# A change to a kernel

A Trainium2 kernel in raw Bass. Each change is traced through the code before it is run; then its result is given, and at the end why.

## The inputs

From the reference program:

~~~python
kernel_name = 'mk_cond_seq_d2_seqx_r4_2e5cb8'
~~~

The reference program's inputs, by name, type and shape:

~~~text
x: float32 [2, 1024, 256]
cond_2048: float32 [2, 512]
mask_BxS_ff1: float32 [2, 1024]
mask_BxSx1_fk1: float32 [2, 1024, 1]
L0_cond_norm_w: float32 [256]
L0_cond_norm_b: float32 [256]
L0_cond_q_w: float32 [256, 256]
L0_cond_q_b: float32 [256]
L0_cond_k_w: float32 [256, 256]
L0_cond_k_b: float32 [256]
L0_cond_v_w: float32 [256, 256]
L0_cond_v_b: float32 [256]
L0_cond_emb_w: float32 [512, 512]
L0_cond_emb_b: float32 [512]
L0_cond_sb_norm_w: float32 [256]
L0_cond_sb_norm_b: float32 [256]
L0_cond_out_w: float32 [256, 256]
L0_cond_out_b: float32 [256]
L1_cond_ln_w: float32 [256]
L1_cond_ln_b: float32 [256]
L1_cond_Wq: float32 [256, 256]
L1_cond_bq: float32 [256]
L1_cond_Wk: float32 [256, 256]
L1_cond_bk: float32 [256]
L1_cond_Wv: float32 [256, 256]
L1_cond_bv: float32 [256]
L1_cond_W_emb: float32 [512, 512]
L1_cond_b_emb: float32 [512]
L1_cond_ln2_w: float32 [256]
L1_cond_ln2_b: float32 [256]
L1_cond_W_out: float32 [256, 256]
L1_cond_b_out: float32 [256]
~~~

## The kernel

This version passes the check below. Parts that the changes do not touch are left out, as marked.

~~~python
from contextlib import ExitStack
import numpy as np
import concourse.bass as bass
from concourse import mybir
def two_layer_conditioned_attention(
    nc: bass.Bass,
    x, cond, mask0, mask1,
    norm_w, norm_b, q_w, q_b, k_w, k_b, v_w, v_b, emb_w, emb_b, sb_norm_w, sb_norm_b, out_w, out_b,
    ln_w, ln_b, Wq, bq, Wk, bk, Wv, bv, W_emb, b_emb, ln2_w, ln2_b, W_out, b_out,
    out,
):
    F32, BF16 = mybir.dt.float32, mybir.dt.bfloat16
    ALU, ACT, AX = mybir.AluOpType, mybir.ActivationFunctionType, mybir.AxisListType
    B, T, D = x.shape
    P = 128
    NT = T // P
    KC = D // P
    HALF = 512
    NH = T // HALF
    H0, H1 = 16, 8
    DH0, DH1 = D // H0, D // H1
    GH = 4
    GC = GH * DH0
    HG = H0 // GH
    G = B * HG
    E = cond.shape[1]
# ... lines 27 to 32 stand in the diff
    ROW_MASK = len(Q_PART) * DH0
    ROW_MAX = ROW_MASK + PARTS
    ROWS = ROW_MAX + PARTS
    SLOTS = 3
    UNITS = GH * NT
    MAXES = UNITS * NH
    names = ["norm_w", "norm_b", "qk_b", "mask0",
             "sb_w", "sb_b", "emb_b0", "ln_w", "ln_b", "bk", "ln2_w", "ln2_b", "emb_b1", "cond", "mask1"]
    sizes = [KC, KC, HG, B * NT, KC, KC, 2 * KC, KC, KC, KC, KC, KC, 2 * KC, B * EC, B * NT]
    COL = dict(zip(names, np.concatenate([[0], np.cumsum(sizes)[:-1]]).astype(int).tolist()))
    NV, NV0 = sum(sizes), COL["sb_w"]
    LN_STEPS = 2 * NT + 1
    TURN = (NT // 4) * KC
    RING = 4
    UNITS_A = HG * NH + NT // 2
# ... lines 48 to 59 left out
    with ctx:
        def sb(name, shape, dt=F32):
            return ctx.enter_context(nc.sbuf_tensor(name, shape, dt))
        def sem(name):
            return ctx.enter_context(nc.semaphore(name))
        xs = sb("xs", [P, B * NT, D])
        work = sb("work", [P, 8192])
        parts = sb("parts", [P, G, PARTS, T], BF16)
        qs = sb("qs", [P, SLOTS, GH, T], BF16)
        ks = sb("ks", [P, SLOTS, GH, T], BF16)
# ... lines 70 to 73 left out
        bias_rows = sb("bias_rows", [P, 5, D])
        wo0 = sb("wo0", [P, KC, D])
        ident = sb("ident", [P, P])
        blocks = sb("blocks", [P, P])
        vecs = sb("vecs", [NV0, P])
        vecs2 = sb("vecs2", [NV - NV0, P])
        cols = sb("cols", [P, NV])
        mrow = sb("mrow", [B * NT, P])
        mrest = sb("mrest", [B * NT, 2, P])
        mparts = sb("mparts", [B * NT, PARTS, P], BF16)
# ... lines 84 to 88 left out
        halfmax = sb("halfmax", [P, UNITS, NH])
        negmax = sb("negmax", [P, UNITS])
        crest = sb("crest", [UNITS, 1, P])
        cparts = sb("cparts", [UNITS, PARTS, P], BF16)
# ... lines 93 to 100 stand in the diff
        rksum = sb("rksum", [P, B, KC])
        qmax = sb("qmax", [P, B, NT, H1, 1])
        qsum = sb("qsum", [P, B, NT, H1, 1])
        rqsum = sb("rqsum", [P, B, NT, H1, 1])
# ... lines 105 to 107 left out
        def by_tile(flat):
            return flat.rearrange("p (t d) -> p t d", d=D)
        def by_channel(flat):
            return flat.rearrange("p (k n) -> p k n", k=KC)
        TD = NT * D
        late = parts[:, :].rearrange("p g r n -> p (g r n)").bitcast(F32)
        w1 = late[:, 0:4 * KC * D].rearrange("p (w k c) -> p w k c", w=4, k=KC)
        embw = late[:, 2 * TD:4 * TD].rearrange("p (l e c) -> p l e c", l=2, e=EC)
        v_flat = v_all[:, :].rearrange("p g t c -> p (g t c)")
        zs_in = [by_tile(work[:, 0:TD]), by_tile(work[:, TD:2 * TD])]
        hT = [by_channel(work[:, 2 * TD:3 * TD]), by_channel(work[:, 3 * TD:4 * TD])]
        zs = [by_tile(late[:, TD:2 * TD]), zs_in[1]]
        kE = [by_channel(late[:, 2 * TD:3 * TD]), by_channel(floats(ks[:, 0]))]
        kN = [by_tile(late[:, 3 * TD:4 * TD]), by_tile(floats(ks[:, 1]))]
        v1 = [by_tile(late[:, 4 * TD:5 * TD]), by_tile(v_flat[:, 0:TD])]
        q1 = [by_tile(late[:, 5 * TD:6 * TD]), by_tile(v_flat[:, TD:2 * TD])]
        qT = [by_channel(work[:, 0:TD]), by_channel(floats(qs[:, 0]))]
        mrows1 = floats(ks[:, 2])
        prob = work[:, :].rearrange("p (u j n) -> p u j n", u=2, j=GH)
        early = y_all[:, :].rearrange("p g t c -> p (g t c)")
        wqk = early[:, 0:KC * HG * P].rearrange("p (k g c) -> p k g c", k=KC, g=HG)
        wv0 = early[:, 1024:1024 + KC * D].rearrange("p (k c) -> p k c", k=KC)
        rest = early[:, 1536:2560].rearrange("p (u n) -> p u n", n=HALF)
        vtmp = early[:, 2560:3584].rearrange("p (u n) -> p u n", n=2 * D)
        bank = [ctx.enter_context(nc.psum_tensor(f"bank{i}", [P, 2 * HALF], F32)) for i in range(4)]
        B8 = [bank[i // 2][:, (i % 2) * HALF:(i % 2 + 1) * HALF] for i in range(8)]
        sT = bank[0:2]
        sN = B8[4:6]
        acc = bank[3]
        vec_in, vec2_in, w_in, wv_in, wo_in, mask_in = sem("vec_in"), sem("vec2_in"), sem("w_in"), sem("wv_in"), sem("wo_in"), sem("mask_in")
        x_in = [sem(f"x{b}_in") for b in range(B)]
        mask_out, parts_out, stack_in, cmax_out, cmax_in, late_in, stored = sem("mask_out"), sem("parts_out"), sem("stack_in"), sem("cmax_out"), sem("cmax_in"), sem("late_in"), sem("stored")
        ident_ready, ones_ready, krows_ready, qrows_ready, blocks_ready = sem("ident_ready"), sem("ones_ready"), sem("krows_ready"), sem("qrows_ready"), sem("blocks_ready")
        vecT_ready, cols_ready, msplit_step, mparts_ready = sem("vecT_ready"), sem("cols_ready"), sem("msplit_step"), sem("mparts_ready")
        ln_step, var_ready, std_ready, z_ready = sem("ln_step"), sem("var_ready"), sem("std_ready"), sem("z_ready")
        turn_ready, turn_read = sem("turn_ready"), sem("turn_read")
        pj_ready, pj_read = sem("pj_ready"), sem("pj_read")
        part1_ready, part2_ready, part3_ready = sem("part1_ready"), sem("part2_ready"), sem("part3_ready")
        v_ready = sem("v_ready")
        biased = sem("biased")
        sN_ready, sN_read = sem("sN_ready"), sem("sN_read")
        neg_ready, csplit_step, cparts_ready = sem("neg_ready"), sem("csplit_step"), sem("cparts_ready")
        sT_ready, exp_done, vs_ready, pv_done = sem("sT_ready"), sem("exp_done"), sem("vs_ready"), sem("pv_done")
        yT_ready, rden_ready = sem("yT_ready"), sem("rden_ready")
        scond_ready, emb_ready, mod_step, mod_ready, mrows_in, mrows_ready = sem("scond_ready"), sem("emb_ready"), sem("mod_step"), sem("mod_ready"), sem("mrows_in"), sem("mrows_ready")
        kmax_ready, kexp_ready, rk_ready, rq_ready = sem("kmax_ready"), sem("kexp_ready"), sem("rk_ready"), sem("rq_ready")
        v1_ready, q_step, qsub_ready, qexp_ready = sem("v1_ready"), sem("q_step"), sem("qsub_ready"), sem("qexp_ready")
        mask_rows = nc.dram_tensor("mask_rows", [PARTS, B, T], BF16, kind="Internal").ap()
        part_rows = nc.dram_tensor("part_rows", [G, P, PARTS, T], BF16, kind="Internal").ap()
        max_rows = nc.dram_tensor("max_rows", [PARTS, GH, T], BF16, kind="Internal").ap()
        block = ctx.enter_context(nc.Block())
        def tiles(ap):
            return ap.rearrange("b (t p) d -> p (b t) d", p=P)
        AHEAD = UNITS // NH
# ... lines 162 to 167 stand in the diff
                y_at = min(len(units), RING_UNITS // 3)
                units[y_at:y_at] = [("y", -1, n) for n in range(NH)]
            if with_max:
                units += [("max", 2, m) for m in range(4 if more else 0)] + [("neg", 1, 0)] + [("max", 2, m) for m in range(4, AHEAD if more else 0)]
            i, plan = 0, []
            for kind, dg, m in units:
                plan.append((i if with_max else RING_UNITS // 3 + i, kind, dg, m))
                i += 2 if kind == "neg" else 1
            return plan
        def ring_start(g):
            head = MAXES + 2 + AHEAD
            if isinstance(g, int):
                per = [RING_UNITS - NH] + [RING_UNITS] * (G - 3) + [RING_UNITS - AHEAD] + [NH]
                return head + sum(per[:g])
            return g * RING_UNITS + (head - NH)
        STACKS = 2 * len(Q_PART) + 1
        @block.sync
        def _(sp):
            sp.dma_start(xs[:, 0:NT, :], tiles(x)[:, 0:NT, :]).then_inc(x_in[0], 16)
            def rows(name, src, n, first=False):
                dst, at, done = (vecs, COL[name], vec_in) if first else (vecs2, COL[name] - NV0, vec2_in)
                sp.dma_start(dst[at:at + n, :], src.rearrange("(r p) -> r p", p=P)).then_inc(done, 16)
            rows("norm_w", norm_w, KC, True)
            rows("norm_b", norm_b, KC, True)
            for side, src in enumerate((q_b, k_b)):
                sp.dma_start(vecs[COL["qk_b"]:COL["qk_b"] + HG, side * GC:(side + 1) * GC],
                             src.rearrange("(g c) -> g c", c=GC)).then_inc(vec_in, 16)
            rows("mask0", mask0.rearrange("b t -> (b t)"), B * NT, True)
            for kc in range(KC):
                for side, src in enumerate((q_w, k_w)):
                    sp.dma_start(wqk[:, kc, :, side * GC:(side + 1) * GC],
                                 src[kc * P:(kc + 1) * P, :].rearrange("p (g c) -> p g c", c=GC)).then_inc(w_in, 16)
# ... lines 200 to 209 left out
            sp.dma_start(wo0[:, :, :], out_w.rearrange("(k p) c -> p k c", p=P)).then_inc(wo_in, 16)
            sp.wait_ge(mparts_ready, 1)
            sp.dma_start(mask_rows.rearrange("r b (t p) -> (b t) r p", p=P), mparts[:, :, :]).then_inc(mask_out, 16)
            def stack(g, slot):
                for side, (dst, order) in enumerate(((qs, Q_PART), (ks, K_PART))):
                    for r, part in enumerate(order):
                        sp.dma_start(dst[r * DH0:(r + 1) * DH0, slot, :, :],
                                     part_rows[g, side * GC:(side + 1) * GC, part, :].rearrange("(j p) n -> p j n", p=DH0)).then_inc(stack_in, 16)
                sp.dma_start(ks[ROW_MASK:ROW_MAX, slot, :, :],
                             mask_rows[:, g // HG, :].unsqueeze(1).to_broadcast([PARTS, GH, T])).then_inc(stack_in, 16)
            def load_max(g, slot):
                sp.wait_ge(cparts_ready, g + 1)
                sp.dma_start(max_rows.rearrange("r j (t p) -> (j t) r p", p=P), cparts[:, :, :]).then_inc(cmax_out, 16)
                sp.wait_ge(cmax_out, (g + 1) * 16)
                sp.dma_start(qs[ROW_MAX:ROWS, slot, :, :], max_rows).then_inc(cmax_in, 16)
            sp.wait_ge(mask_out, 16)
            sp.wait_ge(krows_ready, 1)
            sp.wait_ge(qrows_ready, 1)
            for g in range(HG):
                sp.wait_ge(part3_ready, (g + 1) * NH)
                sp.dma_start(part_rows[g], parts[:, g]).then_inc(parts_out, 16)
                if g < 2:
                    sp.wait_ge(parts_out, 16 * (g + 1))
                    stack(g, g)
                    sp.wait_ge(stack_in, (g + 1) * 16 * STACKS)
            for g in range(HG, G):
                sp.wait_ge(part3_ready, (g + 1) * NH)
                sp.dma_start(part_rows[g], parts[:, g]).then_inc(parts_out, 16)
            sp.wait_ge(parts_out, 16 * G)
            for i, src in enumerate((emb_w, W_emb)):
                sp.dma_start(embw[:, i], src.rearrange("(e p) c -> p e c", p=P)).then_inc(late_in, 16)
            for i, src in enumerate((Wq, Wk, Wv, W_out)):
                sp.dma_start(w1[:, i], src.rearrange("(k p) c -> p k c", p=P)).then_inc(late_in, 16)
            load_max(0, 0)
            def serve(g, refill):
                if refill:
                    sp.wait_ge(stack_in, (g + 2) * (16 * STACKS))
                    sp.wait_ge(sT_ready, g * UNITS + 4)
                    stack(g + 2, sp.snap((g + 2) % SLOTS))
                load_max(g + 1, sp.snap((g + 1) % SLOTS) if refill else (g + 1) % SLOTS)
            with sp.Fori(0, G - 2) as g:
                serve(g, True)
            sp.wait_ge(sT_ready, (G - 2) * UNITS + 4)
            sp.dma_start(mrows1, mask1.rearrange("b t o -> (b t o)").partition_broadcast(P)).then_inc(mrows_in, 16)
            serve(G - 2, False)
            for b in range(B):
                for half in range(2):
                    sp.wait_ge(pj_read, RING + stage_start("out1", b) + (half + 1) * NT // 4)
                    at = b * NT + half * NT // 2
                    sp.dma_start(tiles(out)[:, at:at + NT // 2, :], xs[:, at:at + NT // 2, :]).then_inc(stored, 16)
            sp.wait_ge(stored, 2 * B * 16)
        @block.gpsimd
        def _(pool):
            pool.memset(ident[:, :], 0.0).then_inc(ident_ready, 1)
            pool.wait_ge(ident_ready, 1)
# ... lines 265 to 271 stand in the diff
            pool.wait_ge(blocks_ready, 1)
            for j in range(P // DH1):
                pool.wait_ge(blocks_ready, 1 + j)
                pool.memset(blocks[j * DH1:(j + 1) * DH1, j * DH1:(j + 1) * DH1], 1.0).then_inc(blocks_ready, 1)
            pool.wait_ge(blocks_ready, 1 + P // DH1)
            with pool.Fori(0, B) as b:
                for u in range(HG * NH):
                    hg, n = u // NH, u % NH
                    pool.wait_ge(part2_ready, b * (HG * NH) + u + 1)
                    pool.tensor_tensor(parts[:, b * HG + hg, 2, n * HALF:(n + 1) * HALF], rest[:, u % 2, :],
                                       parts[:, b * HG + hg, 1, n * HALF:(n + 1) * HALF], op=ALU.subtract).then_inc(part3_ready, 1)
            pool.wait_ge(wv_in, 16 * 6)
            pool.wait_ge(z_ready, B * NT)
            for b in range(B):
                pool.tensor_tensor(xs[:, b * NT:(b + 1) * NT, :], xs[:, b * NT:(b + 1) * NT, :],
                                   bias_rows[:, 1:2, :].to_broadcast([P, NT, D]), op=ALU.add).then_inc(biased, 1)
# ... lines 288 to 291 left out
            pool.wait_ge(v_ready, B * NT)
# ... lines 293 to 296 left out
            for b in range(B):
                pool.wait_ge(z_ready, (LN["in1", b] + 1) * NT)
                pool.tensor_tensor(xs[:, b * NT:(b + 1) * NT, :], xs[:, b * NT:(b + 1) * NT, :],
                                   bias_rows[:, 4:5, :].to_broadcast([P, NT, D]), op=ALU.add).then_inc(biased, 1)
        @block.scalar
        def _(act):
# ... lines 303 to 305 left out
            def scaled(kind, b, A, Bc, func):
                for i in range(TURN):
                    q, kc = i // KC, i % KC
                    act.wait_ge(turn_ready, TURN_NO[kind, b] * TURN + i + 1)
                    act.activation(hT[b][:, kc, q * HALF:(q + 1) * HALF], B8[i], func, scale=A(kc), bias=Bc(kc)).then_inc(turn_read, 1)
# ... lines 311 to 314 left out
            for b in range(B):
# ... lines 316 to 318 left out
                for u in range(HG * NH):
                    hg, n = u // NH, u % NH
                    dst = parts[:, b * HG + hg, :, n * HALF:(n + 1) * HALF]
                    act.wait_ge(pj_ready, b * UNITS_A + u + 1)
                    act.activation(dst[:, 0, :], B8[4 + u % 4], ACT.Identity, bias=col("qk_b", hg)).then_inc(part1_ready, 1)
                    act.wait_ge(pj_read, RING + b * UNITS_A + u + 1)
                    act.activation(dst[:, 1, :], rest[:, u % 2, :], ACT.Copy).then_inc(part2_ready, 1)
                for i in range(NT):
                    act.wait_ge(pj_read, RING + b * UNITS_A + HG * NH + i // 2 + 1)
                    act.activation(v_all[:, b * HG:(b + 1) * HG, i, :], vtmp[:, i // 2 % 2, i % 2 * D:(i % 2 + 1) * D].rearrange("p (g c) -> p g c", g=HG),
                                   ACT.Copy, scale=col("mask0", b * NT + i)).then_inc(v_ready, 1)
            act.wait_ge(cols_ready, 2)
            act.activation(scond[:, :, :], cols[:, COL["cond"]:COL["cond"] + B * EC], ACT.Silu).then_inc(scond_ready, 1)
            def attend(g, first=False, last_group=False):
                for u in range(UNITS):
# ... lines 334 to 342 left out
                    if u == 2 * GH and last_group:
                        deviations("mid0", 0)
# ... lines 345 to 347 left out
            act.wait_ge(part3_ready, G * NH)
            attend(0, True)
            with act.Fori(1, G - 1) as g:
# ... lines 351 to 361 stand in the diff
                scaled("in1", b, lambda kc: col("ln_w", kc), lambda kc: col("ln_b", kc), ACT.Identity)
            for b in range(B):
                for kc in range(KC):
                    act.wait_ge(kmax_ready, b * KC + kc + 1)
                    act.activation(kE[b][:, kc, :], kE[b][:, kc, :], ACT.Exp, bias=kmax[:, b, kc:kc + 1], accum_out=ksum[:, b, kc:kc + 1]).then_inc(kexp_ready, 1)
            for b in range(B):
# ... lines 368 to 371 left out
                for i in range(TURN):
                    act.wait_ge(turn_ready, TURN_NO["kT", b] * TURN + i + 1)
                    act.activation(kN[b][:, 2 * i:2 * i + 2, :].rearrange("p t d -> p (t d)"), B8[i], ACT.Copy).then_inc(turn_read, 1)
                for i in range(NT):
                    act.wait_ge(pj_read, RING + stage_start("values", b) + i // 2 + 1)
                    act.activation(v1[b][:, i, :], v1[b][:, i, :], ACT.Copy, scale=col("mask1", b * NT + i)).then_inc(v1_ready, 1)
                for i in range(TURN):
                    n, kc = i // KC, i % KC
                    act.wait_ge(turn_ready, TURN_NO["qT", b] * TURN + i + 1)
                    act.activation(qT[b][:, kc, n * HALF:(n + 1) * HALF], B8[i], ACT.Copy).then_inc(turn_read, 1)
# ... lines 382 to 388 stand in the diff
                k = TURN_NO[kind, b]
                if k > 0:
                    pe.wait_ge(turn_read, (k - 1) * TURN + i + 1)
                return B8[i]
            def ln_transposes(kind, b, z):
                for i in range(TURN):
                    q, kc = i // KC, i % KC
                    o = turn_bank(kind, b, i)
                    if kc == 0:
                        pe.wait_ge(z_ready, LN[kind, b] * NT + 4 * q + 4)
                    for t in range(4):
                        last = pe.transpose(o[:, t * P:(t + 1) * P], z[:, 4 * q + t, kc * P:(kc + 1) * P], ident[:, :])
                    last.then_inc(turn_ready, 1)
                pe.wait_ge(turn_read, (TURN_NO[kind, b] + 1) * TURN)
            def product(unit, pieces):
                pe.wait_ge(pj_read, unit + 1)
                for terms in pieces:
                    for i, (o, l, r) in enumerate(terms):
                        last = pe.matmul(o, l, r, start=(i == 0), stop=(i == len(terms) - 1))
                last.then_inc(pj_ready, 1)
# ... lines 409 to 436 stand in the diff
                    pe.matmul(o, qs[0:ROW_MAX, slot, j, qt * P:(qt + 1) * P], ks[0:ROW_MAX, slot, j, n * HALF:(n + 1) * HALF],
                              start=True, stop=True).then_inc(sN_ready, 1)
                elif kind == "y":
                    pe.wait_ge(yT_ready, g + 1)
                    for t in range(4):
                        last = pe.transpose(o[:, t * P:(t + 1) * P], yT[:, (4 * m + t) * P:(4 * m + t + 1) * P], ident[:, :])
                    last.then_inc(sN_ready, 1)
                else:
                    pe.wait_ge(neg_ready, g + 1)
                    pe.transpose(o[0:UNITS, 0:P], negmax[:, :], ident[:, :]).then_inc(sN_ready, 2)
            def values(g, c, n):
                if n == 0:
                    pe.wait_ge(exp_done, g * UNITS + (c + 1) * GH)
# ... lines 450 to 456 stand in the diff
                    last = pe.matmul(acc[32 * j:32 * j + 32, n * HALF:(n + 1) * HALF], vs[:, c, j, :], prob[:, c % 2, j, n * HALF:(n + 1) * HALF],
                                     start=(c == 0), stop=(c == NT - 1), skip_group_check=True)
                if n == NH - 1:
                    last.then_inc(pv_done, 1)
            def attend(g, slots, first=False, last_group=False, more=True):
                at = ring_start(g)
                plan = ring_plan(not first, not last_group, more)
                pe.wait_ge(cmax_in, (g + 1) * 16)
                if not last_group:
                    pe.wait_ge(stack_in, (g + 2) * (16 * STACKS))
                turn = done = 0
                def turns(k):
                    nonlocal turn, done
                    turn += k
                    while done < len(plan) and plan[done][0] * TURNS < turn * RING_UNITS:
                        i, kind, dg, m = plan[done]
                        if kind == "max" and dg == 2 and m == 0:
                            pe.wait_ge(stack_in, (g + 3) * (16 * STACKS))
                        fill(kind, g + dg, m, slots[max(dg, 0)], at, m if last_group else i)
                        done += 1
                for c in range(NT):
                    for j in range(GH):
# ... lines 479 to 481 left out
                        for n in range(NH):
                            last = pe.matmul(sT[u % 2][:, n * HALF:(n + 1) * HALF], ks[0:ROWS, slots[0], j, c * P:(c + 1) * P],
                                             qs[0:ROWS, slots[0], j, n * HALF:(n + 1) * HALF], start=True, stop=True)
                            if n == NH - 1:
                                last.then_inc(sT_ready, 1)
# ... lines 487 to 492 left out
                            turns(VALUES_TURNS // 2)
                            values(g - 1, NT - 1, j - 1)
                            turns(VALUES_TURNS // 2)
# ... lines 496 to 519 stand in the diff
            attend(G - 2, ((G - 2) % SLOTS, (G - 1) % SLOTS, 0), more=False)
            attend(G - 1, ((G - 1) % SLOTS, 0, 0), last_group=True)
            for n in range(NH):
                values(G - 1, NT - 1, n)
            pe.wait_ge(exp_done, G * UNITS)
            for m in range(NH):
                fill("y", G - 1, m, 0, ring_start(G), m)
            pe.wait_ge(wo_in, 16)
            pe.wait_ge(sN_read, ring_start(G) + NH)
            def ring(at, i):
                return B8[4 + (at + i) % RING]
            def stage(name, b, w):
                at = stage_start(name, b)
                for s in range(NT // 2):
                    product(at + s, rows_times(b, w, s, ring(at, s)))
            for b in range(B):
                ln_transposes("mid0", b, zs[b])
                stage("out0", b, wo0)
            for b in range(B):
                ln_transposes("in1", b, zs[b])
                at = stage_start("keys", b)
                for u in range(KC * NH):
                    kc, n = u // NH, u % NH
                    product(at + u, [[(ring(at, u), w1[:, 1, i, kc * P:(kc + 1) * P], hT[b][:, i, n * HALF:(n + 1) * HALF]) for i in range(KC)]])
            for b in range(B):
                stage("queries", b, w1[:, 0])
            for b in range(B):
                for i in range(TURN):
# ... lines 548 to 550 left out
                    for t in range(2):
                        for kc in range(KC):
                            last = pe.transpose(o[:, (t * KC + kc) * P:(t * KC + kc + 1) * P],
                                                kE[b][:, kc, (2 * i + t) * P:(2 * i + t + 1) * P], ident[:, :])
                    last.then_inc(turn_ready, 1)
                stage("values", b, w1[:, 2])
                for i in range(TURN):
# ... lines 558 to 560 left out
                    for t in range(4):
                        last = pe.transpose(o[:, t * P:(t + 1) * P], q1[b][:, 4 * n + t, kc * P:(kc + 1) * P], ident[:, :])
# ... lines 563 to 569 left out
            for b in range(B):
                pe.wait_ge(turn_read, (TURN_NO["qT", b] + 1) * TURN)
                pe.wait_ge(pj_read, RING + stage_start("att", b) + KC)
# ... lines 573 to 580 left out
        def _(dve):
            def layer_norm(kind, b, src, z):
                L = LN[kind, b]
                base = L * LN_STEPS
                for t in range(NT):
                    dve.bn_stats(stats[:, b, t, :], src(t)).then_inc(ln_step, 1)
                dve.wait_ge(ln_step, base + NT)
                for t in range(NT):
                    dve.bn_aggr(mv[:, b, t, :], stats[:, b, t, :]).then_inc(ln_step, 1)
                dve.wait_ge(ln_step, base + 2 * NT)
                dve.tensor_scalar_add(var[:, b, :], mv[:, b, :, 1], EPS).then_inc(var_ready, 1)
                dve.wait_ge(std_ready, L + 1)
                dve.reciprocal(rstd[:, b, :], std[:, b, :]).then_inc(ln_step, 1)
                dve.wait_ge(ln_step, base + LN_STEPS)
                for t in range(NT):
                    dst = z[:, t, :]
                    s = src(t)
# ... lines 598 to 643 stand in the diff
                        dve.wait_ge(cmax_out, g * 16)
                    src, base = src[0:UNITS, 0:P], g * 2
                    dve.tensor_copy(cparts[:, 0, :], src).then_inc(csplit_step, 1)
                    dve.wait_ge(csplit_step, base + 1)
                    dve.tensor_tensor(crest[:, 0, :], src, cparts[:, 0, :], op=ALU.subtract).then_inc(sN_read, 2)
                    dve.wait_ge(sN_read, at + i + 2)
                    dve.tensor_copy(cparts[:, 1, :], crest[:, 0, :]).then_inc(csplit_step, 1)
                    dve.wait_ge(csplit_step, base + 2)
                    dve.tensor_tensor(cparts[:, 2, :], crest[:, 0, :], cparts[:, 1, :], op=ALU.subtract).then_inc(cparts_ready, 1)
                    return
                dve.wait_ge(sN_ready, at + i + 1)
                if kind == "max":
                    r, n = m // NH, m % NH
                    dve.tensor_reduce(halfmax[:, r, n:n + 1], src, axis=AX.X, op=ALU.max, negate=True).then_inc(sN_read, 1)
                    if m == MAXES - 1:
                        dve.wait_ge(sN_read, at + i + 1)
                        dve.tensor_reduce(negmax[:, :], halfmax[:, :, :], axis=AX.X, op=ALU.min).then_inc(neg_ready, 1)
                        dve.wait_ge(neg_ready, g + 1)
                else:
                    src = src.rearrange("p (u c) -> p u c", c=32)
                    dve.reciprocal(rden[:, m, :, :], src[:, :, DH0:DH0 + 1]).then_inc(rden_ready, 1)
# ... lines 665 to 702 stand in the diff
            for m in range(NH):
                read("y", G - 1, m, ring_start(G), m)
            dve.wait_ge(sN_read, ring_start(G) + NH)
            def ring(at, i):
                return B8[4 + (at + i) % RING]
            def pair(o):
                return o.rearrange("p (t d) -> p t d", d=D)
            def add_rows(name, b):
                at = stage_start(name, b)
                for s in range(NT // 2):
                    xt = xs[:, b * NT + 2 * s:b * NT + 2 * s + 2, :]
                    dve.wait_ge(pj_ready, at + s + 1)
                    dve.tensor_tensor(xt, xt, pair(ring(at, s)), op=ALU.add).then_inc(pj_read, 1)
            def add_bias(name, b, dst, row):
                at = stage_start(name, b)
                for s in range(NT // 2):
                    dve.wait_ge(pj_ready, at + s + 1)
                    dve.tensor_tensor(dst[:, 2 * s:2 * s + 2, :], pair(ring(at, s)), bias_rows[:, row:row + 1, :].to_broadcast([P, 2, D]),
                                      op=ALU.add).then_inc(pj_read, 1)
# ... lines 722 to 730 left out
            for b in range(B):
                dve.wait_ge(pj_read, RING + stage_start("out0", b) + NT // 2)
# ... lines 733 to 802 left out
~~~

## The check

Each version is built for the chip and then run in the instruction-level simulator with its race detector on. The run must end, and the outputs must be finite and agree with the reference within bounds. A version can fail by a data race, a semaphore race, a deadlock, NaN or inf, wrong values, a read of memory that it has not written, or a refusal by the build. The simulator fills memory that was never written with NaN and refuses most reads of bytes that still belong to an earlier tile.

## Change 1, to the kernel above

~~~diff
--- before.py
+++ after.py
@@ -27,6 +27,7 @@
     EC = E // P
     EPS = 1e-5
     BIG = 1e6
+    BF16_ONES = float(np.array([0x3F803F80], np.uint32).view(np.float32)[0])
     Q_PART = [0, 0, 0, 1, 1, 2]
     K_PART = [0, 1, 2, 0, 1, 0]
     PARTS = 3
@@ -93,8 +94,8 @@
         rden = sb("rden", [P, NH, 4 * GH, 1])
         scond = sb("scond", [P, B, EC])
         emb = sb("emb", [P, 2, 2 * KC, B])
-        modA = sb("modA", [P, 2, B, KC])
-        modB = sb("modB", [P, 2, B, KC])
+        modA = sb("modA", [P, 2, KC, B])
+        modB = sb("modB", [P, 2, KC, B])
         fence = sb("fence", [P, 1])
         kmax = sb("kmax", [P, B, KC])
         ksum = sb("ksum", [P, B, KC])
@@ -162,6 +163,12 @@
         RING_UNITS = MAXES + 2 + NH
         VALUES_TURNS = 4
         TURNS = NT * (GH * NH + VALUES_TURNS * NH)
+        BESIDE_A = 3
+        prologue = [("max", 0, m) for m in range(MAXES)] + [("neg", 0, 0), ("neg", 0, 1)] + [("max", 1, m) for m in range(AHEAD)]
+        def prologue_share(u):
+            return [(i, *prologue[i]) for i in range(u * BESIDE_A, (u + 1) * BESIDE_A)]
+        def prologue_rest():
+            return [(i, *prologue[i]) for i in range(UNITS_A * BESIDE_A, len(prologue))]
         def ring_plan(with_y, with_max, more):
             units = [("max", 1, m) for m in range(AHEAD, MAXES)] if with_max else []
             if with_y:
@@ -265,7 +272,8 @@
             pool.affine_select(out=ident[:, :], in_=ident[:, :], compare_op=ALU.not_equal, fill=1.0, base=0,
                                pattern=[[-1, P]], channel_multiplier=1).then_inc(ident_ready, 1)
             pool.wait_ge(ident_ready, 2)
-            pool.memset(ks[96:P, :, :, :], 1.0).then_inc(krows_ready, 1)
+            pool.memset(qs[96:P, :, :, :].rearrange("p s j n -> p (s j n)").bitcast(F32), BF16_ONES).then_inc(qrows_ready, 1)
+            pool.memset(ks[96:P, :, :, :].rearrange("p s j n -> p (s j n)").bitcast(F32), BF16_ONES).then_inc(krows_ready, 1)
             pool.wait_ge(krows_ready, 1)
             pool.memset(vs[:, :, :, DH0:32], 1.0).then_inc(ones_ready, 1)
             pool.memset(blocks[:, :], 0.0).then_inc(blocks_ready, 1)
@@ -351,11 +359,11 @@
                 attend(g)
             attend(G - 1, last_group=True)
             finish(G - 1)
-            act.wait_ge(mod_ready, 2 * KC)
+            act.wait_ge(mod_ready, 2)
             for b in range(B):
                 if b > 0:
                     deviations("mid0", b)
-                scaled("mid0", b, lambda kc: modA[:, 0, b, kc:kc + 1], lambda kc: modB[:, 0, b, kc:kc + 1], ACT.Silu)
+                scaled("mid0", b, lambda kc: modA[:, 0, kc, b:b + 1], lambda kc: modB[:, 0, kc, b:b + 1], ACT.Silu)
             for b in range(B):
                 deviations("in1", b)
             for b in range(B):
@@ -382,7 +390,7 @@
             for b in range(B):
                 deviations("mid1", b)
             for b in range(B):
-                scaled("mid1", b, lambda kc: modA[:, 1, b, kc:kc + 1], lambda kc: modB[:, 1, b, kc:kc + 1], ACT.Silu)
+                scaled("mid1", b, lambda kc: modA[:, 1, kc, b:b + 1], lambda kc: modB[:, 1, kc, b:b + 1], ACT.Silu)
         @block.tensor
         def _(pe):
             def turn_bank(kind, b, i):
@@ -409,28 +417,12 @@
             def rows_times(b, w, s, o):
                 return [[(o[:, i * D:(i + 1) * D], hT[b][:, kc, (2 * s + i) * P:(2 * s + i + 1) * P], w[:, kc, :]) for kc in range(KC)]
                         for i in range(2)]
-            pe.wait_ge(vec_in, 16 * 5)
-            pe.wait_ge(ident_ready, 2)
-            pe.transpose(B8[7][:, 0:NV0], vecs[:, :], ident[0:NV0, 0:NV0]).then_inc(vecT_ready, 1)
-            pe.wait_ge(cols_ready, 1)
-            for b in range(B):
-                ln_transposes("in0", b, zs_in[b])
-                if b == 0:
-                    pe.wait_ge(w_in, 16 * 2 * KC)
-                for u in range(HG * NH):
-                    hg, n = u // NH, u % NH
-                    product(b * UNITS_A + u, [[(B8[4 + u % 4], wqk[:, kc, hg, :], hT[b][:, kc, n * HALF:(n + 1) * HALF]) for kc in range(KC)]])
-                if b == 0:
-                    pe.wait_ge(wv_in, 16 * 6)
-                for s in range(NT // 2):
-                    u = HG * NH + s
-                    product(b * UNITS_A + u, rows_times(b, wv0, s, B8[4 + u % 4]))
-            pe.wait_ge(vec2_in, 16 * 11)
-            pe.transpose(B8[0][:, NV0:NV], vecs2[:, :], ident[0:NV - NV0, 0:NV - NV0]).then_inc(vecT_ready, 1)
-            def fill(kind, g, m, slot, at, i):
-                o = sN[i % 2]
-                if not isinstance(at, int) or at + i >= 2:
-                    pe.wait_ge(sN_read, at + i - 1)
+            def fill(kind, g, m, slot, at, i, banks=sN):
+                o = banks[i % len(banks)]
+                if kind == "neg" and m == 1:
+                    return
+                if not isinstance(at, int) or at + i >= len(banks):
+                    pe.wait_ge(sN_read, at + i + 1 - len(banks))
                 if kind == "max":
                     r, n = m // NH, m % NH
                     j, qt = r // NT, r % NT
@@ -450,7 +442,7 @@
                     if c == 0:
                         pe.wait_ge(vs_ready, g + 1)
                         if isinstance(g, int) and g == 0:
-                            pe.wait_ge(mod_step, 2 * 2 * KC)
+                            pe.wait_ge(mod_step, 2)
                         else:
                             pe.wait_ge(yT_ready, g)
                 for j in range(GH):
@@ -496,24 +488,50 @@
                 assert first or turn == TURNS
                 turns(TURNS)
                 assert done == len(plan)
-            pe.wait_ge(pj_read, RING + B * UNITS_A)
-            pe.wait_ge(stack_in, 16 * STACKS)
-            for i in range(MAXES):
-                fill("max", 0, i, 0, 0, i)
-            fill("neg", 0, 0, 0, 0, MAXES)
-            pe.wait_ge(stack_in, 2 * 16 * STACKS)
-            for m in range(AHEAD):
-                fill("max", 1, m, 1, 0, MAXES + 2 + m)
-            pe.wait_ge(late_in, 16 * 6)
-            pe.wait_ge(scond_ready, 1)
-            for l in range(2):
-                for oc in range(2 * KC):
-                    at = (l * 2 * KC + oc) * B
-                    for e in range(EC):
-                        last = pe.matmul(B8[7][:, at:at + B], embw[:, l, e, oc * P:(oc + 1) * P], scond[:, :, e],
-                                         start=(e == 0), stop=(e == EC - 1))
-            last.then_inc(emb_ready, 1)
-            pe.wait_ge(cols_ready, 2)
+            pe.wait_ge(vec_in, 16 * 5)
+            pe.wait_ge(ident_ready, 2)
+            pe.transpose(B8[7][:, 0:NV0], vecs[:, :], ident[0:NV0, 0:NV0]).then_inc(vecT_ready, 1)
+            pe.wait_ge(cols_ready, 1)
+            for b in range(B):
+                ln_transposes("in0", b, zs_in[b])
+                if b == 0:
+                    pe.wait_ge(w_in, 16 * 2 * KC)
+                for u in range(UNITS_A):
+                    hg, n, s = u // NH, u % NH, u - HG * NH
+                    if b == 0 and s == 0:
+                        pe.wait_ge(wv_in, 16 * 6)
+                    if s < 0:
+                        product(b * UNITS_A + u, [[(B8[4 + u % 4], wqk[:, kc, hg, :], hT[b][:, kc, n * HALF:(n + 1) * HALF]) for kc in range(KC)]])
+                    else:
+                        product(b * UNITS_A + u, rows_times(b, wv0, s, B8[4 + u % 4]))
+                    if b == B - 1:
+                        if u == 0:
+                            pe.wait_ge(stack_in, 16 * STACKS)
+                        for i, kind, g, m in prologue_share(u):
+                            fill(kind, g, m, g, 0, i, B8[0:4])
+                if b == 0:
+                    pe.wait_ge(vec2_in, 16 * 11)
+                    pe.transpose(B8[0][:, NV0:NV], vecs2[:, :], ident[0:NV - NV0, 0:NV - NV0]).then_inc(vecT_ready, 1)
+                    pe.wait_ge(cols_ready, 2)
+            def condition(k):
+                if k == 0:
+                    pe.wait_ge(pj_read, RING + B * UNITS_A)
+                    pe.wait_ge(late_in, 16 * 2)
+                    pe.wait_ge(scond_ready, 1)
+                l, oc = k // (2 * KC), k % (2 * KC)
+                for e in range(EC):
+                    last = pe.matmul(B8[7][:, k * B:(k + 1) * B], embw[:, l, e, oc * P:(oc + 1) * P], scond[:, :, e], start=(e == 0), stop=(e == EC - 1))
+                if k == 2 * 2 * KC - 1:
+                    last.then_inc(emb_ready, 1)
+            columns = 0
+            for i, kind, g, m in prologue_rest():
+                if (kind, g, m) == ("max", 1, 0):
+                    pe.wait_ge(stack_in, 2 * 16 * STACKS)
+                fill(kind, g, m, g, 0, i, B8[0:4])
+                if len(prologue) - i <= 4 * (2 * 2 * KC - columns) and columns < 2 * 2 * KC:
+                    condition(columns)
+                    columns += 1
+            pe.wait_ge(sN_read, len(prologue))
             attend(0, (0, 1, 2), first=True)
             with pe.Fori(1, G - 2) as g:
                 attend(g, (pe.snap(g % SLOTS), pe.snap((g + 1) % SLOTS), pe.snap((g + 2) % SLOTS)))
@@ -598,46 +616,13 @@
                     if len(s.shape) == 3:
                         dst = dst.rearrange("p (g c) -> p g c", g=HG)
                     dve.tensor_scalar(dst, s, mv[:, b, t, 0:1], rstd[:, b, t:t + 1], op0=ALU.subtract, op1=ALU.mult).then_inc(z_ready, 1)
-            dve.memset(qs[96:P, :, :, :], 1.0).then_inc(qrows_ready, 1)
             dve.memset(negmax[:, 0:1], 0.0).then_inc(pj_read, RING)
             dve.wait_ge(vecT_ready, 1)
             dve.tensor_copy(cols[:, 0:NV0], B8[7][:, 0:NV0]).then_inc(cols_ready, 1)
-            for b in range(B):
-                dve.wait_ge(x_in[b], 16)
-                layer_norm("in0", b, lambda t: xs[:, b * NT + t, :], zs_in[b])
-            dve.wait_ge(mask_in, 16)
-            dve.tensor_scalar(mrest[:, 0, :], mrow[:, :], 1.0, BIG, op0=ALU.subtract, op1=ALU.mult).then_inc(msplit_step, 1)
-            dve.wait_ge(msplit_step, 1)
-            dve.tensor_copy(mparts[:, 0, :], mrest[:, 0, :]).then_inc(msplit_step, 1)
-            dve.wait_ge(msplit_step, 2)
-            dve.tensor_tensor(mrest[:, 1, :], mrest[:, 0, :], mparts[:, 0, :], op=ALU.subtract).then_inc(msplit_step, 1)
-            dve.wait_ge(msplit_step, 3)
-            dve.tensor_copy(mparts[:, 1, :], mrest[:, 1, :]).then_inc(msplit_step, 1)
-            dve.wait_ge(msplit_step, 4)
-            dve.tensor_tensor(mparts[:, 2, :], mrest[:, 1, :], mparts[:, 1, :], op=ALU.subtract).then_inc(mparts_ready, 1)
-            for b in range(B):
-                for u in range(HG * NH):
-                    hg, n = u // NH, u % NH
-                    c = COL["qk_b"] + hg
-                    dve.wait_ge(part1_ready, b * (HG * NH) + u + 1)
-                    if b > 0 or u >= 2:
-                        dve.wait_ge(part3_ready, b * (HG * NH) + u - 1)
-                    dve.scalar_tensor_tensor(out=rest[:, u % 2, :], in0=B8[4 + u % 4], scalar=cols[:, c:c + 1],
-                                             in1=parts[:, b * HG + hg, 0, n * HALF:(n + 1) * HALF],
-                                             op0=ALU.add, op1=ALU.subtract).then_inc(pj_read, 1)
-                if b == 0:
-                    dve.wait_ge(wv_in, 16 * 6)
-                for s in range(NT // 2):
-                    u = HG * NH + s
-                    dve.wait_ge(pj_ready, b * UNITS_A + u + 1)
-                    if b > 0 or s >= 2:
-                        dve.wait_ge(v_ready, b * NT + 2 * (s - 1))
-                    dve.tensor_tensor(vtmp[:, s % 2, :].rearrange("p (t d) -> p t d", d=D), B8[4 + u % 4].rearrange("p (t d) -> p t d", d=D),
-                                      bias_rows[:, 0:1, :].to_broadcast([P, 2, D]), op=ALU.add).then_inc(pj_read, 1)
-            dve.wait_ge(vecT_ready, 2)
-            dve.tensor_copy(cols[:, NV0:NV], B8[0][:, NV0:NV]).then_inc(cols_ready, 1)
-            def read(kind, g, m, at, i):
-                src = sN[i % 2]
+            def read(kind, g, m, at, i, banks=sN):
+                src = banks[i % len(banks)]
+                if kind == "neg" and m == 1:
+                    return
                 if kind == "neg":
                     dve.wait_ge(sN_ready, at + i + 2)
                     if not isinstance(g, int) or g > 0:
@@ -665,38 +650,69 @@
                     dve.wait_ge(rden_ready, g * NH + m + 1)
                     dve.tensor_tensor(y_all[:, g, 4 * m:4 * m + 4, :].rearrange("p t (j c) -> p (t j) c", c=DH0), src[:, :, 0:DH0],
                                       rden[:, m, :, :].to_broadcast([P, 4 * GH, DH0]), op=ALU.mult).then_inc(sN_read, 1)
+            for b in range(B):
+                dve.wait_ge(x_in[b], 16)
+                layer_norm("in0", b, lambda t: xs[:, b * NT + t, :], zs_in[b])
+            dve.wait_ge(mask_in, 16)
+            dve.tensor_scalar(mrest[:, 0, :], mrow[:, :], 1.0, BIG, op0=ALU.subtract, op1=ALU.mult).then_inc(msplit_step, 1)
+            dve.wait_ge(msplit_step, 1)
+            dve.tensor_copy(mparts[:, 0, :], mrest[:, 0, :]).then_inc(msplit_step, 1)
+            dve.wait_ge(msplit_step, 2)
+            dve.tensor_tensor(mrest[:, 1, :], mrest[:, 0, :], mparts[:, 0, :], op=ALU.subtract).then_inc(msplit_step, 1)
+            dve.wait_ge(msplit_step, 3)
+            dve.tensor_copy(mparts[:, 1, :], mrest[:, 1, :]).then_inc(msplit_step, 1)
+            dve.wait_ge(msplit_step, 4)
+            dve.tensor_tensor(mparts[:, 2, :], mrest[:, 1, :], mparts[:, 1, :], op=ALU.subtract).then_inc(mparts_ready, 1)
+            for b in range(B):
+                def share(u):
+                    if b == B - 1:
+                        for i, kind, g, m in prologue_share(u):
+                            read(kind, g, m, 0, i, B8[0:4])
+                for u in range(HG * NH):
+                    hg, n = u // NH, u % NH
+                    c = COL["qk_b"] + hg
+                    dve.wait_ge(part1_ready, b * (HG * NH) + u + 1)
+                    if b > 0 or u >= 2:
+                        dve.wait_ge(part3_ready, b * (HG * NH) + u - 1)
+                    dve.scalar_tensor_tensor(out=rest[:, u % 2, :], in0=B8[4 + u % 4], scalar=cols[:, c:c + 1],
+                                             in1=parts[:, b * HG + hg, 0, n * HALF:(n + 1) * HALF],
+                                             op0=ALU.add, op1=ALU.subtract).then_inc(pj_read, 1)
+                    share(u)
+                if b == 0:
+                    dve.wait_ge(wv_in, 16 * 6)
+                for s in range(NT // 2):
+                    u = HG * NH + s
+                    dve.wait_ge(pj_ready, b * UNITS_A + u + 1)
+                    if b > 0 or s >= 2:
+                        dve.wait_ge(v_ready, b * NT + 2 * (s - 1))
+                    dve.tensor_tensor(vtmp[:, s % 2, :].rearrange("p (t d) -> p t d", d=D), B8[4 + u % 4].rearrange("p (t d) -> p t d", d=D),
+                                      bias_rows[:, 0:1, :].to_broadcast([P, 2, D]), op=ALU.add).then_inc(pj_read, 1)
+                    share(u)
+                if b == 0:
+                    dve.wait_ge(vecT_ready, 2)
+                    dve.tensor_copy(cols[:, NV0:NV], B8[0][:, NV0:NV]).then_inc(cols_ready, 1)
             def beside(g, first=False, last_group=False, more=True):
                 for i, kind, dg, m in ring_plan(not first, not last_group, more):
                     read(kind, g + dg, m, ring_start(g), i if not last_group else m)
-            for i in range(MAXES):
-                read("max", 0, i, 0, i)
-            read("neg", 0, 0, 0, MAXES)
-            for m in range(AHEAD):
-                read("max", 1, m, 0, MAXES + 2 + m)
+            for i, kind, g, m in prologue_rest():
+                read(kind, g, m, 0, i, B8[0:4])
+            def by_col(name, n):
+                return cols[:, COL[name]:COL[name] + n].unsqueeze(2).to_broadcast([P, n, B])
             dve.wait_ge(emb_ready, 1)
             bank_emb = B8[7][:, 0:2 * 2 * KC * B].rearrange("p (l o b) -> p l o b", l=2, b=B)
-            n = 0
             for l in range(2):
-                for oc in range(2 * KC):
-                    c = COL[f"emb_b{l}"] + oc
-                    dve.tensor_scalar(emb[:, l, oc, :], bank_emb[:, l, oc, :], cols[:, c:c + 1], None, op0=ALU.add).then_inc(mod_step, 1)
-                    n += 1
-            dve.wait_ge(mod_step, n)
-            for l, (w, s) in enumerate((("sb_w", "sb_b"), ("ln2_w", "ln2_b"))):
-                for kc in range(KC):
-                    cw, cb = COL[w] + kc, COL[s] + kc
-                    dve.tensor_scalar(modA[:, l, :, kc], emb[:, l, kc, :], 1.0, cols[:, cw:cw + 1], op0=ALU.add, op1=ALU.mult).then_inc(mod_step, 1)
-                    dve.tensor_scalar(modB[:, l, :, kc], emb[:, l, kc, :], 1.0, cols[:, cb:cb + 1], op0=ALU.add, op1=ALU.mult).then_inc(mod_step, 1)
-                    n += 2
-            dve.wait_ge(mod_step, n)
-            for l in range(2):
-                for kc in range(KC):
-                    dve.tensor_tensor(modB[:, l, :, kc], modB[:, l, :, kc], emb[:, l, KC + kc, :], op=ALU.add).then_inc(mod_ready, 1)
+                dve.tensor_tensor(emb[:, l], bank_emb[:, l], by_col(f"emb_b{l}", 2 * KC), op=ALU.add).then_inc(mod_step, 1)
             beside(0, first=True)
             with dve.Fori(1, G - 2) as g:
                 beside(g)
             beside(G - 2, more=False)
             layer_norm("mid0", 0, lambda t: y_all[:, 0:HG, t, :], zs[0])
+            for l, (w, b) in enumerate((("sb_w", "sb_b"), ("ln2_w", "ln2_b"))):
+                for mod, name in ((modA, w), (modB, b)):
+                    dve.scalar_tensor_tensor(out=mod[:, l], in0=emb[:, l, 0:KC, :], scalar=1.0, in1=by_col(name, KC), op0=ALU.add, op1=ALU.mult).then_inc(mod_step, 1)
+            dve.wait_ge(mod_step, 6)
+            for l in range(2):
+                dve.tensor_tensor(modB[:, l], modB[:, l], emb[:, l, KC:2 * KC, :], op=ALU.add).then_inc(mod_ready, 1)
             beside(G - 1, last_group=True)
             dve.wait_ge(mrows_in, 16)
             dve.tensor_scalar(mrows1, mrows1, 1.0, BIG, op0=ALU.subtract, op1=ALU.mult).then_inc(mrows_ready, 1)
~~~

### Trace

1. Hunks in order.
 - BF16_ONES constant.
 - modA/modB shape becomes [P,2,KC,B].
 - A prologue list with `prologue_share`/`prologue_rest`.
 - gpsimd memsets rows 96..127 of qs and ks through an F32 bitcast; qrows_ready moves from DVE to gpsimd.
 - ACT waits mod_ready 2 and indexes modA/modB the new way (mid0 and mid1).
 - PE: `fill` takes a bank list, and the values wait becomes mod_step 2. The product loop is interleaved with score maxima on B8[0:4], the vecs2 transpose moves after b=0, and `condition` waits late_in 16*2 where the old code waited 16*6.
 - DVE: `read` takes a bank list, shares sit inside the product loop, and emb and mod work is batched, with the mod part after layer_norm mid0.

2. Constants. `work` has 8192 = 4*TD words, so TD=2048. This fits D=256, T=1024, NT=8, KC=2, NH=2. With B=2: G=8, UNITS=32, MAXES=64, AHEAD=16, UNITS_A=8+4=12, TURN=4. The prologue holds 64+2+16=82 units, and ring_start(0) is MAXES+2+AHEAD=82, so the sN_read count stays aligned. Shares cover i=0..35 and the rest covers 36..81.

3. The memsets. 0x3F803F80 as one F32 word is two bf16 ones, and each row has 3*4*1024 bf16, an even count. sync waits both krows_ready 1 and qrows_ready 1 before any stack DMA overwrites those rows. The writer is still ahead of every reader.

4. Do the early fills overwrite banks 0..3 in use? ln_transposes ends with `pe.wait_ge(turn_read, (TURN_NO[kind, b] + 1) * TURN)`, so ACT has read those banks. i=0..3 need no sN_read wait. i=4 waits sN_read 1, which is the read of unit 0. Middle, i=35: waits 32, the read of unit 31 on bank 3. Around neg: i=64 is in bank 0, i=65 returns at once, i=66 waits 63 (bank 2, last used by 62), i=67 waits 64. i=68 returns to bank 0 and waits 65. Neg raises sN_read from 64 to 66 only at the subtract, its second and last PSUM read. i=81 waits 78, bank 1, last used by 77. The counts agree.

5. Does the interleaving deadlock? PE in b=1 at u=0 waits stack_in for group 0. That needs part3 of group 0, from the b=0 work already issued, and sync sends it without needing later units. DVE reads product u, then shares 3u..3u+2, in PE's issue order. product(12+u) waits pj_read 12+u+1, which with the RING offset of 4 is the read of unit u-4 of that batch. No cycle appears.

6. vecs2 transpose into B8[0] columns NV0:NV. It follows turn_read for b=0, and PE waits cols_ready 2 before the b=1 transposes reuse bank 0. DVE copies after `vecT_ready, 2`. The bank is ordered on both sides.

7. Condition columns. 82-i <= 4*(8-columns) first holds at i=50, then at 54, and so on up to 78, eight columns in all, with emb_ready raised at k=7. They write B8[7], free after pj_read RING+24. Each start/stop pair is complete before the next start, so clearing the bank's written bits loses no open sum. acc uses banks 6 and 7 only after mod_step 2, which are the two DVE adds reading B8[7].

8. mod work. mod_step counts 2 from emb plus 4 products, and the wait is 6; mod_ready reaches 2. The products read emb long after its adds, behind DVE's own later waits such as ln_step inside layer_norm. modA[:, l, kc, b:b+1] matches the layout emb[:, l, kc, b]. The values agree.

9. late_in. Who raises it? sync issues, with no wait between them, two DMAs for embw and four for w1:
 `sp.dma_start(embw[:, i], ...).then_inc(late_in, 16)` for i=0,1, then `sp.dma_start(w1[:, i], ...).then_inc(late_in, 16)` for i=0..3.
 The total is 96. The old PE line waited `late_in, 16 * 6`, which only the complete set can meet. The new line is `pe.wait_ge(late_in, 16 * 2)`. Can 32 be reached without both embw loads complete? The Trainium skill's DMA page says completion is not FIFO per issuing engine, that each DMA posts up to sixteen separate increments, and that DMAs in flight sharing one semaphore can fill each other's count. So embw[1] may have contributed 10 while w1[0] contributed 6, and the wait passes with embw[1] partly absent.

10. Does something else order them? sync's next wait after the six is cparts_ready inside load_max(0, 0); nothing stands between the DMAs. The other partial waits here differ: stack(1) is issued only after sync waits for stack_in of group 0, parts_out is waited one DMA at a time for g<2, and x0_in/x1_in are separate semaphores. The vec_in, w_in, wv_in and vec2_in waits take full totals. Only late_in is waited part way with all increments in flight.

11. Companion check on w1. Its first printed reader is the keys product, `w1[:, 1, i, ...]`. The removed 96 wait ordered it. In the printed PE tail there are waits for wo_in, sN_read, z_ready, turn_read and pj_read, none on late_in. The w1 reads thus have no `late_in` wait that covers their DMAs.

12. Weighing. Banks, counts, the mod layout and the memsets hold up. The 32-of-96 wait exists on every schedule, and it is met before attend(0), well ahead of the w1 reads in the keys stage. The forecast is a semaphore race at `late_in`.

Verdict before the run: it fails with a semaphore race (chance of passing: 4 in 100).

### Result

The version failed with a semaphore race.

~~~text
SemaphoreRace: PE (I-1317) waits for semaphore $113 late_in >= 32, which can be met by SP (I-134) (incremented it to 16), SP (I-135) (incremented it to 32) and also by SP (I-138) (incremented it to 80), SP (I-139) (incremented it to 96): on hardware the wait may pass after either.
~~~

## Trying a fix

Step 9 found this fault. The PE wait `late_in >= 32` means the two `embw` loads, SP I-134 and I-135; I-138 and I-139, which reach 80 and 96, are later `w1` loads. Step 11's missing `w1` wait is mended too.

~~~diff
--- before.py
+++ after.py
@@ -246,4 +246,5 @@
             for i, src in enumerate((emb_w, W_emb)):
                 sp.dma_start(embw[:, i], src.rearrange("(e p) c -> p e c", p=P)).then_inc(late_in, 16)
+            sp.wait_ge(late_in, 16 * 2)
             for i, src in enumerate((Wq, Wk, Wv, W_out)):
                 sp.dma_start(w1[:, i], src.rearrange("(k p) c -> p k c", p=P)).then_inc(late_in, 16)
@@ -544,4 +545,5 @@
                 fill("y", G - 1, m, 0, ring_start(G), m)
             pe.wait_ge(wo_in, 16)
+            pe.wait_ge(late_in, 16 * 6)
             pe.wait_ge(sN_read, ring_start(G) + NH)
             def ring(at, i):
~~~

With SP waiting for 32 before it issues a `w1` load, only the `embw` loads can meet the early PE wait. The later wait for all 96 orders every `w1` read. SP's wait needs only its own two DMAs, so it closes no cycle, and no total changes. The remaining risk is a fault in the interleaved prologue or the batched modulation that this message hid. Chance of passing: 85 in 100.

The patched version passed the check.

The pass confirms that the two waits together remove the race; the second was not tested alone, and the patched version was not run on a chip. The patch cures the fault with more order than needed: `sp.wait_ge(late_in, 16 * 2)` also holds back the `w1` loads until both `embw` loads have landed. That gives up their overlap, which a separate semaphore for the `embw` loads would keep. `load_max(0, 0)` gets no new order from it: its `cparts_ready` wait needs the `neg` unit at i=64, which PE issues after its own `late_in` wait at i=50.

## Why change 1 failed

The deciding rule: where a wait counts the increments of DMAs in flight, an increment that it does not count is safe only when it is ordered after that wait, or after the increments the wait counts. The Trainium skill's DMA page gives the reason, as step 9 says. Before the change the PE wait took the full 96, so no increment was left uncounted. By that page a chip could feed stale `embw` bytes to the matmul; how often was not measured.

The trace in hindsight. Step 9 decided it: 32 of 96 with all six DMAs in flight, and its 16 + 10 + 6 = 32 example recounts. Step 10 rightly found no wait of `sync` between the six. The totals that step 10 gives for `wv_in` and `vec2_in` rest on left-out lines. Step 11's other finding, `w1` read with no printed `late_in` wait covering its four loads, does not appear in the message, which names only the wait at PE I-1317. The patched version does not have it: PE waits for all 96 before the later stages. The pass also supports the bank counts of step 4, the order of steps 5 to 7 and the batched modulation of step 8, which the repair leaves unchanged.

To carry over. When a wait on a semaphore shared by several DMAs in flight is lowered from the full total to a part, check whether the later DMAs can supply that count. Check also which later readers, like those of `w1`, relied on the old full wait.
